# A change to a kernel

A Trainium2 kernel in raw Bass. Each change is traced through the code before it is run; then its result is given, and at the end why.

## The inputs

The reference program's inputs, by name, type and shape:

~~~text
x: float32 [16, 64, 128]
ctx_512: float32 [16, 64, 64]
itok_BxS2xS_0_7: int32 [16, 64, 64]
L0_xattn_proj_in: float32 [8, 256, 128]
L0_xattn_proj_out: float32 [8, 128, 256]
L0_ffn_w_gate: int32 [384, 128]
L0_ffn_w_up: int32 [384, 128]
L0_ffn_w_down: int32 [128, 384]
~~~

## The kernel

This version passes the check below.

~~~python
import concourse.bass as bass
from concourse import mybir
from contextlib import ExitStack
def xattn_ffn_program(
    nc: bass.Bass,
    x_tok: bass.AP,
    x_feat: bass.AP,
    ctx_kt: bass.AP,
    ids_kt: bass.AP,
    w_experts: bass.AP,
    w_ffn: bass.AP,
    out_feat: bass.AP,
):
    f32 = mybir.dt.float32
    f32r = mybir.dt.float32r
    i32 = mybir.dt.int32
    ALU = mybir.AluOpType
    ACT = mybir.ActivationFunctionType
    P = 128
    E = w_experts.shape[1]
    T = x_feat.shape[1]
    N = 512
    Q = N // 2
    HALVES = T // N
    TILES = T // P
    TPH = N // P
    STEPS = HALVES * E
    CH = w_experts.shape[2] // 2 // P
    M = STEPS * CH
    HR = 4
    LAG = 2
    MR = 3
    FC = w_ffn.shape[1] // 3 // P
    QUARTERS = T // Q
    K = QUARTERS * FC
    HI_BY_DVE = (K - 2, K - 1)
    BY_POOL = K // 2
    GROUPS = [range(0, 2), range(2, TPH), range(TPH, TILES), range(TILES, TILES + TPH),
              range(TILES + TPH, TILES + TPH + 2), range(TILES + TPH + 2, 2 * TILES)]
    BEHIND = 3
    OTHER_BANK = (1, 5)
    BY_DVE = [2, 2, 0, 0, 2, 0]
    WARM = 9
    EPS = 1e-5
    SCALE = 1.0 / 127.0
    with ExitStack() as ctx:
        def sb(name, shape, dt=f32):
            return ctx.enter_context(nc.sbuf_tensor(name, shape, dt))
        def bank(name):
            return ctx.enter_context(nc.psum_tensor(name, [P, N], f32))
        def sem(name):
            return ctx.enter_context(nc.semaphore(name))
        xt = sb("xt", [P, TILES, P])
        acc = sb("acc", [P, T])
        cw = sb("cw", [P, T])
        ids = sb("ids", [P, T], i32)
        we = sb("we", [P, E, 2 * CH * P])
        wf = sb("wf", [P, 3 * FC * P], i32)
        ident = sb("ident", [P, P])
        ones = sb("ones", [P, P], f32r)
        zero = sb("zero", [P, N], f32r)
        neg_half = sb("neg_half", [P, TPH])
        table = sb("table", [P, 1])
        stats = sb("stats", [P, 2 * TILES, 6])
        mv = sb("mv", [P, 2 * TILES, 2])
        veps = sb("veps", [P, 2 * TILES])
        rstd = sb("rstd", [P, 2 * TILES])
        shift = sb("shift", [P, 2 * TILES])
        xn = sb("xn", [P, 2 * TILES, P])
        nh = sb("nh", [P, 2 * T], f32r)
        nl = sb("nl", [P, 2 * T], f32r)
        weh = sb("weh", [P, E, 2 * CH * P], f32r)
        wel = sb("wel", [P, E, 2 * CH * P], f32r)
        wff = sb("wff", [P, 3 * FC * P])
        wfh = sb("wfh", [P, 3 * FC * P], f32r)
        wfl = sb("wfl", [P, 3 * FC * P], f32r)
        chl = sb("chl", [P, T], f32r)
        msk = sb("msk", [P, MR, N], f32r)
        gbc = sb("gbc", [P, 2, N])
        gated = sb("gated", [P, 2, N])
        hh = sb("hh", [P, HR, N], f32r)
        hl = sb("hl", [P, HR, N], f32r)
        sg = sb("sg", [P, HR, Q])
        prod = sb("prod", [P, HR, Q])
        fh = sb("fh", [P, K, Q], f32r)
        fl = sb("fl", [P, K, Q], f32r)
        res = sb("res", [P, T])
        hid = [bank(f"hid{i}") for i in range(HR)]
        outp = [bank(f"outp{i}") for i in range(2)]
        gate_ps = bank("gate_ps")
        tr_ps = bank("tr_ps")
        x0_in = [sem(f"x0_in{i}") for i in range(2)]
        x1_in = sem("x1_in")
        cw_in = [sem(f"cw_in{h}") for h in range(HALVES)]
        ids_in = [sem(f"ids_in{h}") for h in range(HALVES)]
        we_in = [sem(f"we_in{e}") for e in range(E)]
        wf_in = sem("wf_in")
        acc_in = sem("acc_in")
        zero_ready = sem("zero_ready")
        zeroed = sem("zeroed")
        ones_ready = sem("ones_ready")
        ident_ready = sem("ident_ready")
        stats_ready = sem("stats_ready")
        aggr_ready = sem("aggr_ready")
        veps_ready = sem("veps_ready")
        rstd_ready = sem("rstd_ready")
        shift_ready = sem("shift_ready")
        y_turned = sem("y_turned")
        n_turned = sem("n_turned")
        norm_ready = sem("norm_ready")
        norm_act_ready = sem("norm_act_ready")
        nh_ready = sem("nh_ready")
        nl_ready = sem("nl_ready")
        w_float = sem("w_float")
        w_hi = sem("w_hi")
        w_lo = sem("w_lo")
        chi_ready = sem("chi_ready")
        chl_ready = sem("chl_ready")
        mask_ready = sem("mask_ready")
        gate_done = sem("gate_done")
        gbc_ready = sem("gbc_ready")
        hid_done = sem("hid_done")
        hh_ready = sem("hh_ready")
        hl_ready = sem("hl_ready")
        out_done = sem("out_done")
        gated_ready = sem("gated_ready")
        acc_done = sem("acc_done")
        acc_last = sem("acc_last")
        up_done = sem("up_done")
        sg_ready = sem("sg_ready")
        prod_ready = sem("prod_ready")
        fh_ready = sem("fh_ready")
        fl_pool_ready = sem("fl_pool_ready")
        fl_ready = sem("fl_ready")
        down_done = sem("down_done")
        res_ready = sem("res_ready")
        stored = sem("stored")
        block = ctx.enter_context(nc.Block())
        def half(t, h):
            return t[:, h * N:(h + 1) * N]
        def quarter(t, q):
            return t[:, q * Q:(q + 1) * Q]
        def group_cols(g):
            return slice(GROUPS[g].start * P, GROUPS[g].stop * P)
        def group_bank(g):
            return gate_ps if g in OTHER_BANK else tr_ps
        def turned_tile(g, i):
            b = i - GROUPS[g].start
            return group_bank(g)[:, b * P:(b + 1) * P]
        def ffn_block(b):
            return slice(b * FC * P, (b + 1) * FC * P)
        @block.sync
        def _(sp):
            def load_routing(h):
                sp.dma_start(half(cw, h), half(ctx_kt, h)).then_inc(cw_in[h], 16)
                sp.dma_start(half(ids, h), half(ids_kt, h)).then_inc(ids_in[h], 16)
            def load_expert(e):
                sp.dma_start(we[:, e, :], w_experts[:, e, :]).then_inc(we_in[e], 16)
            for i in range(2):
                sp.dma_start(xt[:, 2 * i:2 * i + 2, :], x_tok[:, 2 * i:2 * i + 2, :]).then_inc(x0_in[i], 16)
            load_expert(0)
            load_expert(1)
            load_routing(0)
            load_expert(2)
            sp.dma_start(xt[:, TPH:TILES, :], x_tok[:, TPH:TILES, :]).then_inc(x1_in, 16)
            load_expert(3)
            sp.dma_start(acc[:, :], x_feat).then_inc(acc_in, 16)
            for e in range(4, E):
                load_expert(e)
            load_routing(1)
            sp.dma_start(wf[:, :], w_ffn).then_inc(wf_in, 16)
            for q in range(QUARTERS):
                sp.wait_ge(res_ready, q + 1)
                sp.dma_start(quarter(out_feat, q), quarter(res, q)).then_inc(stored, 16)
            sp.wait_ge(stored, 16 * QUARTERS)
        @block.gpsimd
        def _(pool):
            def lo_expert(e):
                pool.wait_ge(w_hi, e + 1)
                for parts in ((0, 1), (1, 2)) if e < 2 else ((0, 2),):
                    c = slice(parts[0] * CH * P, parts[1] * CH * P)
                    nc.gpsimd.tensor_tensor(wel[:, e, c], we[:, e, c], weh[:, e, c].bitcast(f32),
                                            ALU.subtract).then_inc(w_lo, parts[1] - parts[0])
            def lo_ffn(b):
                pool.wait_ge(w_float, b + 1)
                pool.wait_ge(w_hi, E + b + 1)
                c = ffn_block(b)
                nc.gpsimd.tensor_tensor(wfl[:, c], wff[:, c], wfh[:, c].bitcast(f32),
                                        ALU.subtract).then_inc(w_lo, 1)
            def reciprocal_root(g):
                pool.wait_ge(veps_ready, g + 1)
                r = slice(GROUPS[g].start, GROUPS[g].stop)
                nc.gpsimd.tensor_tensor(rstd[:, r], veps[:, r], neg_half[:, 0:len(GROUPS[g])],
                                        ALU.pow).then_inc(rstd_ready, 1)
            def accumulate(n, c=slice(0, N)):
                if n == 0:
                    pool.wait_ge(acc_in, 16)
                else:
                    pool.wait_ge(acc_done, n)
                pool.wait_ge(gated_ready, n + 1)
                a = half(acc, n // E)[:, c]
                nc.gpsimd.tensor_tensor(a, a, gated[:, n % 2, c], ALU.add).then_inc(acc_done, 1)
            def lo_prod(k):
                pool.wait_ge(fh_ready, k + 1)
                nc.gpsimd.tensor_tensor(fl[:, k, :], prod[:, k % HR, :], fh[:, k, :].bitcast(f32),
                                        ALU.subtract).then_inc(fl_pool_ready, 1)
            nc.gpsimd.memset(zero[:, :].bitcast(f32), 0.0).then_inc(zero_ready, 1)
            nc.gpsimd.memset(ident[:, :], 0.0).then_inc(zeroed, 1)
            nc.gpsimd.memset(neg_half[:, :], -0.5).then_inc(zeroed, 1)
            nc.gpsimd.memset(ones[:, :].bitcast(f32), 1.0).then_inc(ones_ready, 1)
            pool.wait_ge(zeroed, 2)
            nc.gpsimd.affine_select(out=ident[:, :], in_=ident[:, :], compare_op=ALU.not_equal, fill=1.0,
                                    base=0, pattern=[[-1, P]], channel_multiplier=1).then_inc(ident_ready, 1)
            reciprocal_root(0)
            reciprocal_root(1)
            for e in range(3):
                lo_expert(e)
            for n in range(STEPS - 1):
                if n + 3 < E:
                    lo_expert(n + 3)
                if E + 3 <= n < E + 6:
                    lo_ffn(n - E - 3)
                if n == 0:
                    reciprocal_root(2)
                accumulate(n, slice(0, N) if n < STEPS - 2 else slice(Q, N))
                if n == E:
                    reciprocal_root(3)
            reciprocal_root(4)
            lo_prod(0)
            reciprocal_root(5)
            for k in range(1, BY_POOL):
                lo_prod(k)
        @block.scalar
        def _(act):
            def hi_expert(e):
                act.wait_ge(we_in[e], 16)
                nc.scalar.activation(weh[:, e, :], we[:, e, :], ACT.Copy).then_inc(w_hi, 1)
            def hi_ffn(b):
                act.wait_ge(wf_in, 16)
                c = ffn_block(b)
                nc.scalar.activation(wff[:, c], wf[:, c], ACT.Copy).then_inc(w_float, 1)
                nc.scalar.activation(wfh[:, c], wf[:, c], ACT.Copy).then_inc(w_hi, 1)
            def normalise(g):
                act.wait_ge(shift_ready, g + 1)
                act.wait_ge(rstd_ready, g + 1)
                for i in GROUPS[g][BY_DVE[g]:]:
                    src = xt[:, i, :] if i < TILES else turned_tile(g, i)
                    nc.scalar.activation(xn[:, i, :], src, ACT.Identity, bias=shift[:, i:i + 1],
                                         scale=rstd[:, i:i + 1]).then_inc(norm_act_ready, 1)
            def hi_norm(g):
                act.wait_ge(n_turned, g + 1)
                c = group_cols(g)
                nc.scalar.activation(nh[:, c], group_bank(g)[:, 0:c.stop - c.start],
                                     ACT.Copy).then_inc(nh_ready, 1)
            def gate_copy(n):
                act.wait_ge(gate_done, n + 1)
                if n >= 2:
                    act.wait_ge(gated_ready, n - 1)
                nc.scalar.activation(gbc[:, n % 2, :], gate_ps[:, :], ACT.Copy).then_inc(gbc_ready, 1)
            def hi_hidden(m):
                act.wait_ge(hid_done, m + 1)
                if m >= HR:
                    act.wait_ge(out_done, m - HR + 1)
                nc.scalar.activation(hh[:, m % HR, :], hid[m % HR][:, :], ACT.Relu).then_inc(hh_ready, 1)
            def silu(k):
                act.wait_ge(up_done, k + 1)
                if k >= HR:
                    act.wait_ge(prod_ready, k - HR + 1)
                nc.scalar.activation(sg[:, k % HR, :], hid[k % HR][:, 0:Q], ACT.Silu,
                                     scale=SCALE).then_inc(sg_ready, 1)
            def hi_prod(k):
                act.wait_ge(prod_ready, k + 1)
                nc.scalar.activation(fh[:, k, :], prod[:, k % HR, :], ACT.Copy).then_inc(fh_ready, 1)
            act.wait_ge(ones_ready, 1)
            nc.scalar.activation(table[:, :], ones[:, 0:1].bitcast(f32), ACT.Silu)
            hi_expert(0)
            hi_expert(1)
            hi_norm(0)
            hi_norm(1)
            for m in range(M):
                if m == 8:
                    normalise(2)
                if m == 12:
                    hi_norm(2)
                if m == 24:
                    normalise(3)
                if m == 28:
                    hi_norm(3)
                hi_hidden(m)
                if m == 0:
                    hi_expert(2)
                if m % CH:
                    n = m // CH
                    if n >= 1:
                        gate_copy(n - 1)
                    if n + 3 < E:
                        hi_expert(n + 3)
                    if E <= n + 1 < E + 3:
                        hi_ffn(n + 1 - E)
            gate_copy(STEPS - 1)
            silu(0)
            silu(1)
            hi_prod(0)
            silu(2)
            hi_prod(1)
            silu(3)
            hi_prod(2)
            silu(4)
            hi_norm(4)
            normalise(5)
            hi_prod(3)
            silu(5)
            hi_prod(4)
            hi_norm(5)
            hi_prod(5)
            silu(6)
            for k in range(7, K):
                silu(k)
                if k - 1 not in HI_BY_DVE:
                    hi_prod(k - 1)
        @block.vector
        def _(dve):
            def layernorm_stats(g):
                if g >= BEHIND:
                    dve.wait_ge(y_turned, g - BEHIND + 1)
                else:
                    dve.wait_ge((*x0_in, x1_in)[g], 16)
                for i in GROUPS[g]:
                    src = xt[:, i, :] if i < TILES else turned_tile(g, i)
                    nc.vector.bn_stats(stats[:, i, :], src).then_inc(stats_ready, 1)
                for i in GROUPS[g]:
                    dve.wait_ge(stats_ready, i + 1)
                    nc.vector.bn_aggr(mv[:, i, :], stats[:, i, :]).then_inc(aggr_ready, 1)
                dve.wait_ge(aggr_ready, GROUPS[g].stop)
                r = slice(GROUPS[g].start, GROUPS[g].stop)
                nc.vector.tensor_scalar(veps[:, r], mv[:, r, 1], EPS, None, ALU.add).then_inc(veps_ready, 1)
            def normalise(g):
                dve.wait_ge(rstd_ready, g + 1)
                r = slice(GROUPS[g].start, GROUPS[g].stop)
                nc.vector.scalar_tensor_tensor(out=shift[:, r], in0=mv[:, r, 0], scalar=-1.0, in1=rstd[:, r],
                                               op0=ALU.mult, op1=ALU.mult).then_inc(shift_ready, 1)
                for i in GROUPS[g][:BY_DVE[g]]:
                    src = xt[:, i, :] if i < TILES else turned_tile(g, i)
                    nc.vector.tensor_scalar(xn[:, i, :], src, mv[:, i, 0:1], rstd[:, i:i + 1],
                                            ALU.subtract, ALU.mult).then_inc(norm_ready, 1)
            def lo_norm(g):
                dve.wait_ge(nh_ready, g + 1)
                c = group_cols(g)
                nc.vector.tensor_tensor(nl[:, c], group_bank(g)[:, 0:c.stop - c.start], nh[:, c].bitcast(f32),
                                        ALU.subtract).then_inc(nl_ready, 1)
            def split_routing(h):
                dve.wait_ge(cw_in[h], 16)
                nc.vector.tensor_copy(half(chl, h), half(cw, h)).then_inc(chi_ready, 1)
                dve.wait_ge(chi_ready, h + 1)
                low = half(chl, h)[P // 2:P, :]
                nc.vector.tensor_tensor(low, half(cw, h)[P // 2:P, :], low.bitcast(f32),
                                        ALU.subtract).then_inc(chl_ready, 1)
            def mask(n):
                h = n // E
                if n % E == 0:
                    dve.wait_ge(ids_in[h], 16)
                    dve.wait_ge(chl_ready, h + 1)
                if n >= MR:
                    dve.wait_ge(gate_done, n - MR + 1)
                nc.vector.scalar_tensor_tensor(out=msk[:, n % MR, :], in0=half(ids, h), scalar=float(n % E),
                                               in1=half(chl, h).bitcast(f32),
                                               op0=ALU.is_equal, op1=ALU.mult).then_inc(mask_ready, 1)
            def lo_hidden(m):
                dve.wait_ge(hh_ready, m + 1)
                nc.vector.scalar_tensor_tensor(out=hl[:, m % HR, :], in0=hid[m % HR][:, :], scalar=0.0,
                                               in1=hh[:, m % HR, :].bitcast(f32),
                                               op0=ALU.max, op1=ALU.subtract).then_inc(hl_ready, 1)
            def apply_gate(n, c=slice(0, N)):
                dve.wait_ge(out_done, CH * (n + 1))
                dve.wait_ge(gbc_ready, n + 1)
                if n >= 2:
                    dve.wait_ge(acc_done, n - 1)
                nc.vector.tensor_tensor(gated[:, n % 2, c], outp[n % 2][:, c], gbc[:, n % 2, c],
                                        ALU.mult).then_inc(gated_ready, 1)
            def accumulate(n, c):
                a = half(acc, n // E)[:, c]
                nc.vector.tensor_tensor(a, a, gated[:, n % 2, c], ALU.add).then_inc(acc_last, 1)
            def multiply(k):
                dve.wait_ge(sg_ready, k + 1)
                if k >= HR:
                    if k - HR < BY_POOL:
                        dve.wait_ge(fl_pool_ready, k - HR + 1)
                    else:
                        dve.wait_ge(fl_ready, k - HR - BY_POOL + 1)
                nc.vector.tensor_tensor(prod[:, k % HR, :], hid[k % HR][:, Q:N], sg[:, k % HR, :],
                                        ALU.mult).then_inc(prod_ready, 1)
            def lo_prod(k):
                if k in HI_BY_DVE:
                    dve.wait_ge(prod_ready, k + 1)
                    nc.vector.tensor_copy(fh[:, k, :], prod[:, k % HR, :]).then_inc(fh_ready, 1)
                dve.wait_ge(fh_ready, k + 1)
                nc.vector.tensor_tensor(fl[:, k, :], prod[:, k % HR, :], fh[:, k, :].bitcast(f32),
                                        ALU.subtract).then_inc(fl_ready, 1)
            def finish(q):
                dve.wait_ge(down_done, FC * (q + 1))
                nc.vector.scalar_tensor_tensor(out=quarter(res, q), in0=outp[q % 2][:, 0:Q],
                                               scalar=SCALE * SCALE, in1=quarter(acc, q),
                                               op0=ALU.mult, op1=ALU.add).then_inc(res_ready, 1)
            left, right = slice(0, Q), slice(Q, N)
            layernorm_stats(0)
            layernorm_stats(1)
            normalise(0)
            normalise(1)
            lo_norm(0)
            lo_norm(1)
            split_routing(0)
            for m in range(M):
                if m == 4:
                    layernorm_stats(2)
                if m == 7:
                    normalise(2)
                if m == 9:
                    split_routing(1)
                if m == 13:
                    lo_norm(2)
                if m == 20:
                    layernorm_stats(3)
                if m == 23:
                    normalise(3)
                if m == 29:
                    lo_norm(3)
                lo_hidden(m)
                if m % CH == 0:
                    mask(m // CH)
                elif m >= 3:
                    apply_gate((m - 3) // CH)
            apply_gate(STEPS - 1, left)
            dve.wait_ge(acc_done, STEPS - 2)
            dve.wait_ge(gated_ready, STEPS - 1)
            accumulate(STEPS - 2, left)
            apply_gate(STEPS - 1, right)
            dve.wait_ge(acc_last, 1)
            dve.wait_ge(gated_ready, STEPS)
            accumulate(STEPS - 1, left)
            dve.wait_ge(acc_done, STEPS - 1)
            dve.wait_ge(gated_ready, STEPS + 1)
            accumulate(STEPS - 1, right)
            multiply(0)
            layernorm_stats(4)
            multiply(1)
            layernorm_stats(5)
            multiply(2)
            normalise(4)
            multiply(3)
            normalise(5)
            multiply(4)
            lo_norm(4)
            multiply(5)
            lo_norm(5)
            multiply(6)
            for k in range(7, K):
                multiply(k)
                lo_prod(k - 1)
                if k in (8, 9):
                    finish(k - 8)
            lo_prod(K - 1)
            finish(2)
            finish(3)
        @block.tensor
        def _(pe):
            def warm_up():
                pe.wait_ge(zero_ready, 1)
                for _ in range(WARM):
                    nc.tensor.matmul(outp[1][:, :], zero[:, 0:P], zero[:, :], start=True, stop=True)
            def turn_norm(g):
                if g == 0:
                    pe.wait_ge(ident_ready, 1)
                elif g == 2:
                    pe.wait_ge(nl_ready, 1)
                if BY_DVE[g]:
                    pe.wait_ge(norm_ready, sum(BY_DVE[:g + 1]))
                if BY_DVE[g] < len(GROUPS[g]):
                    pe.wait_ge(norm_act_ready, GROUPS[g].stop - sum(BY_DVE[:g + 1]))
                for i in GROUPS[g]:
                    last = nc.tensor.transpose(turned_tile(g, i), xn[:, i, :], ident[:, :])
                last.then_inc(n_turned, 1)
            def turn_y(g):
                if g in OTHER_BANK:
                    pe.wait_ge(gbc_ready, STEPS)
                else:
                    pe.wait_ge(nl_ready, g)
                if g == BEHIND:
                    pe.wait_ge(acc_done, E)
                else:
                    pe.wait_ge(acc_last, g - BEHIND + 1)
                for i in GROUPS[g]:
                    c = (i - TILES) * P
                    last = nc.tensor.transpose(turned_tile(g, i), acc[:, c:c + P], ident[:, :])
                last.then_inc(y_turned, 1)
            def gate(n):
                if n == 0:
                    pe.wait_ge(ones_ready, 1)
                    pe.wait_ge(nl_ready, 2)
                else:
                    pe.wait_ge(gbc_ready, n)
                pe.wait_ge(mask_ready, n + 1)
                nc.tensor.matmul(gate_ps[:, :], ones[:, :], msk[:, n % MR, :],
                                 start=True, stop=True).then_inc(gate_done, 1)
            def by_hi(dst, wh, wl, xh, start=True):
                nc.tensor.matmul(dst, wh, xh, start=start, stop=False)
                nc.tensor.matmul(dst, wl, xh, start=False, stop=False)
            def by_lo(dst, wh, xl, stop=True):
                return nc.tensor.matmul(dst, wh, xl, start=False, stop=stop)
            def first_products_by_quarters():
                pe.wait_ge(w_lo, 1)
                for q in range(2):
                    pe.wait_ge(nh_ready, q + 1)
                    for m in range(CH):
                        w = slice(m * P, (m + 1) * P)
                        by_hi(quarter(hid[m], q), weh[:, 0, w], wel[:, 0, w], quarter(nh, q))
                        if m == 0:
                            pe.wait_ge(nl_ready, q + 1)
                        last = by_lo(quarter(hid[m], q), weh[:, 0, w], quarter(nl, q))
                        if q == 1:
                            last.then_inc(hid_done, 1)
            def first_product(m):
                n, c = m // CH, m % CH
                h, e = n // E, n % E
                if c == 0 and h == 0:
                    pe.wait_ge(w_lo, 2 * e + 1)
                if c == 0 and e == 0:
                    pe.wait_ge(nh_ready, BEHIND)
                if m >= HR:
                    pe.wait_ge(hl_ready, m - HR + 1)
                w = slice(c * P, (c + 1) * P)
                by_hi(hid[m % HR][:, :], weh[:, e, w], wel[:, e, w], half(nh, h))
                if c == 0 and e == 0:
                    pe.wait_ge(nl_ready, BEHIND)
                by_lo(hid[m % HR][:, :], weh[:, e, w], half(nl, h)).then_inc(hid_done, 1)
            def second_product(m):
                n, c = m // CH, m % CH
                e = n % E
                if c == 0 and n < E:
                    pe.wait_ge(w_lo, 2 * e + 2)
                if c == 0 and n >= 2:
                    pe.wait_ge(gated_ready, n - 1)
                pe.wait_ge(hh_ready, m + 1)
                w = slice((CH + c) * P, (CH + c + 1) * P)
                by_hi(outp[n % 2][:, :], weh[:, e, w], wel[:, e, w], hh[:, m % HR, :], start=(c == 0))
                pe.wait_ge(hl_ready, m + 1)
                by_lo(outp[n % 2][:, :], weh[:, e, w], hl[:, m % HR, :],
                      stop=(c == CH - 1)).then_inc(out_done, 1)
            def gate_up(k):
                q, c = k // FC, k % FC
                if k == 0:
                    pe.wait_ge(w_lo, 2 * E + 3)
                if k < HR:
                    pe.wait_ge(hl_ready, M - HR + k + 1)
                else:
                    pe.wait_ge(prod_ready, k - HR + 1)
                if c == 0:
                    pe.wait_ge(nh_ready, BEHIND + max(1, q))
                    pe.wait_ge(nl_ready, BEHIND + max(1, q))
                xh, xl = (quarter(t, QUARTERS + q) for t in (nh, nl))
                for b in range(2):
                    w = slice((b * FC + c) * P, (b * FC + c + 1) * P)
                    dst = quarter(hid[k % HR], b)
                    by_hi(dst, wfh[:, w], wfl[:, w], xh)
                    last = by_lo(dst, wfh[:, w], xl)
                last.then_inc(up_done, 1)
            def down(k):
                q, c = k // FC, k % FC
                if c == 0:
                    if q == 0:
                        pe.wait_ge(gated_ready, STEPS - 1)
                    elif q == 1:
                        pe.wait_ge(gated_ready, STEPS + 1)
                    else:
                        pe.wait_ge(res_ready, q - 1)
                w = slice((2 * FC + c) * P, (2 * FC + c + 1) * P)
                dst = outp[q % 2][:, 0:Q]
                pe.wait_ge(fh_ready, k + 1)
                by_hi(dst, wfh[:, w], wfl[:, w], fh[:, k, :], start=(c == 0))
                if k < BY_POOL:
                    pe.wait_ge(fl_pool_ready, k + 1)
                else:
                    pe.wait_ge(fl_ready, k - BY_POOL + 1)
                by_lo(dst, wfh[:, w], fl[:, k, :], stop=(c == FC - 1)).then_inc(down_done, 1)
            warm_up()
            turn_norm(0)
            turn_norm(1)
            first_products_by_quarters()
            for m in range(CH, M + LAG):
                if m == 12:
                    turn_norm(2)
                if m == 20:
                    turn_y(3)
                if m == 28:
                    turn_norm(3)
                if m < M:
                    first_product(m)
                second_product(m - LAG)
                if m % CH == 0:
                    gate(m // CH - 1)
            gate_up(0)
            gate_up(1)
            gate_up(2)
            turn_y(4)
            gate_up(3)
            turn_y(5)
            gate_up(4)
            gate_up(5)
            down(0)
            turn_norm(4)
            down(1)
            gate_up(6)
            down(2)
            turn_norm(5)
            gate_up(7)
            gate_up(8)
            down(3)
            down(4)
            down(5)
            for k in range(9, K):
                gate_up(k)
            for k in range(6, K):
                down(k)
def kernel(x, ctx_512, itok_BxS2xS_0_7, L0_xattn_proj_in, L0_xattn_proj_out,
           L0_ffn_w_gate, L0_ffn_w_up, L0_ffn_w_down):
    import numpy as np
    import concourse.bacc as bacc
    from concourse import mybir
    from concourse.bass_utils import run_bass_kernel_spmd
    P = 128
    x = np.asarray(x)
    B, S, D = x.shape
    T = B * S
    win, wout = np.asarray(L0_xattn_proj_in), np.asarray(L0_xattn_proj_out)
    E, HID, _ = win.shape
    CH = HID // P
    rows = x.reshape(T, D)
    w_experts = np.concatenate(
        [win.transpose(2, 0, 1), wout.reshape(E, D, CH, P).transpose(3, 0, 2, 1).reshape(P, E, CH * D)], axis=2)
    down = np.asarray(L0_ffn_w_down).T
    w_ffn = np.concatenate(
        [np.asarray(L0_ffn_w_gate).T, np.asarray(L0_ffn_w_up).T,
         down.reshape(-1, P, D).transpose(1, 0, 2).reshape(P, -1)], axis=1)
    def choices_first(a):
        a = np.asarray(a).transpose(1, 0, 2).reshape(-1, T)
        return np.concatenate([a, a], axis=0)
    arrays = {
        "x_tok": rows.reshape(T // P, P, D).transpose(1, 0, 2),
        "x_feat": rows.T,
        "ctx_kt": choices_first(ctx_512),
        "ids_kt": choices_first(itok_BxS2xS_0_7),
        "w_experts": w_experts,
        "w_ffn": w_ffn,
    }
    arrays = {k: np.ascontiguousarray(v) for k, v in arrays.items()}
    nc = bacc.Bacc("TRN2", target_bir_lowering=False, num_devices=1)
    ins = [nc.dram_tensor(k, v.shape, mybir.dt.from_np(v.dtype), kind="ExternalInput").ap()
           for k, v in arrays.items()]
    out = nc.dram_tensor("out_feat", (D, T), mybir.dt.float32, kind="ExternalOutput").ap()
    xattn_ffn_program(nc, *ins, out)
    r = run_bass_kernel_spmd(nc, [arrays], core_ids=[0])
    return np.ascontiguousarray(r.results[0]["out_feat"].T).reshape(B, S, D)
~~~

## The check

Each version is built for the chip and then run in the instruction-level simulator with its race detector on. The run must end, and the outputs must be finite and agree with the reference within bounds. A version can fail by a data race, a semaphore race, a deadlock, NaN or inf, wrong values, a read of memory that it has not written, or a refusal by the build. The simulator fills memory that was never written with NaN and refuses most reads of bytes that still belong to an earlier tile.

## Change 1, to the kernel above

~~~diff
--- before.py
+++ after.py
@@ -33,13 +33,14 @@
     FC = w_ffn.shape[1] // 3 // P
     QUARTERS = T // Q
     K = QUARTERS * FC
-    HI_BY_DVE = (K - 2, K - 1)
-    BY_POOL = K // 2
+    HI_BY_DVE = (K - 1,)
+    BY_POOL = (0, 1, 2, 3, 4, 5, 7, 9)
     GROUPS = [range(0, 2), range(2, TPH), range(TPH, TILES), range(TILES, TILES + TPH),
               range(TILES + TPH, TILES + TPH + 2), range(TILES + TPH + 2, 2 * TILES)]
     BEHIND = 3
     OTHER_BANK = (1, 5)
     BY_DVE = [2, 2, 0, 0, 2, 0]
+    ROUTING_AT = 5
     WARM = 9
     EPS = 1e-5
     SCALE = 1.0 / 127.0
@@ -149,6 +150,12 @@
             return group_bank(g)[:, b * P:(b + 1) * P]
         def ffn_block(b):
             return slice(b * FC * P, (b + 1) * FC * P)
+        def lo_taken(engine, k):
+            by_pool = sum(1 for j in BY_POOL if j <= k)
+            if k in BY_POOL:
+                engine.wait_ge(fl_pool_ready, by_pool)
+            else:
+                engine.wait_ge(fl_ready, k + 1 - by_pool)
         @block.sync
         def _(sp):
             def load_routing(h):
@@ -160,8 +167,8 @@
                 sp.dma_start(xt[:, 2 * i:2 * i + 2, :], x_tok[:, 2 * i:2 * i + 2, :]).then_inc(x0_in[i], 16)
             load_expert(0)
             load_expert(1)
+            load_expert(2)
             load_routing(0)
-            load_expert(2)
             sp.dma_start(xt[:, TPH:TILES, :], x_tok[:, TPH:TILES, :]).then_inc(x1_in, 16)
             load_expert(3)
             sp.dma_start(acc[:, :], x_feat).then_inc(acc_in, 16)
@@ -181,6 +188,12 @@
                     c = slice(parts[0] * CH * P, parts[1] * CH * P)
                     nc.gpsimd.tensor_tensor(wel[:, e, c], we[:, e, c], weh[:, e, c].bitcast(f32),
                                             ALU.subtract).then_inc(w_lo, parts[1] - parts[0])
+            def lo_routing(h):
+                pool.wait_ge(acc_done, ROUTING_AT + 1)
+                pool.wait_ge(chi_ready, h + 1)
+                low = half(chl, h)[P // 2:P, :]
+                nc.gpsimd.tensor_tensor(low, half(cw, h)[P // 2:P, :], low.bitcast(f32),
+                                        ALU.subtract).then_inc(chl_ready, 1)
             def lo_ffn(b):
                 pool.wait_ge(w_float, b + 1)
                 pool.wait_ge(w_hi, E + b + 1)
@@ -197,6 +210,8 @@
                     pool.wait_ge(acc_in, 16)
                 else:
                     pool.wait_ge(acc_done, n)
+                if n == ROUTING_AT + 1:
+                    pool.wait_ge(chl_ready, HALVES)
                 pool.wait_ge(gated_ready, n + 1)
                 a = half(acc, n // E)[:, c]
                 nc.gpsimd.tensor_tensor(a, a, gated[:, n % 2, c], ALU.add).then_inc(acc_done, 1)
@@ -223,30 +238,37 @@
                 if n == 0:
                     reciprocal_root(2)
                 accumulate(n, slice(0, N) if n < STEPS - 2 else slice(Q, N))
+                if n == ROUTING_AT:
+                    lo_routing(1)
                 if n == E:
                     reciprocal_root(3)
             reciprocal_root(4)
-            lo_prod(0)
             reciprocal_root(5)
-            for k in range(1, BY_POOL):
+            for k in BY_POOL:
                 lo_prod(k)
         @block.scalar
         def _(act):
             def hi_expert(e):
                 act.wait_ge(we_in[e], 16)
                 nc.scalar.activation(weh[:, e, :], we[:, e, :], ACT.Copy).then_inc(w_hi, 1)
+            def float_ffn(b):
+                act.wait_ge(wf_in, 16)
+                c = ffn_block(b)
+                nc.scalar.activation(wff[:, c], wf[:, c], ACT.Copy).then_inc(w_float, 1)
             def hi_ffn(b):
                 act.wait_ge(wf_in, 16)
                 c = ffn_block(b)
-                nc.scalar.activation(wff[:, c], wf[:, c], ACT.Copy).then_inc(w_float, 1)
                 nc.scalar.activation(wfh[:, c], wf[:, c], ACT.Copy).then_inc(w_hi, 1)
-            def normalise(g):
+            def hi_routing(h):
+                act.wait_ge(cw_in[h], 16)
+                nc.scalar.activation(half(chl, h), half(cw, h), ACT.Copy).then_inc(chi_ready, 1)
+            def normalise(g, j):
                 act.wait_ge(shift_ready, g + 1)
                 act.wait_ge(rstd_ready, g + 1)
-                for i in GROUPS[g][BY_DVE[g]:]:
-                    src = xt[:, i, :] if i < TILES else turned_tile(g, i)
-                    nc.scalar.activation(xn[:, i, :], src, ACT.Identity, bias=shift[:, i:i + 1],
-                                         scale=rstd[:, i:i + 1]).then_inc(norm_act_ready, 1)
+                i = GROUPS[g][j]
+                src = xt[:, i, :] if i < TILES else turned_tile(g, i)
+                nc.scalar.activation(xn[:, i, :], src, ACT.Identity, bias=shift[:, i:i + 1],
+                                     scale=rstd[:, i:i + 1]).then_inc(norm_act_ready, 1)
             def hi_norm(g):
                 act.wait_ge(n_turned, g + 1)
                 c = group_cols(g)
@@ -277,26 +299,30 @@
             hi_expert(1)
             hi_norm(0)
             hi_norm(1)
+            hi_expert(2)
             for m in range(M):
-                if m == 8:
-                    normalise(2)
+                n = m // CH
+                if 7 <= m < 7 + TPH:
+                    normalise(2, m - 7)
                 if m == 12:
                     hi_norm(2)
-                if m == 24:
-                    normalise(3)
+                if 23 <= m < 23 + TPH:
+                    normalise(3, m - 23)
                 if m == 28:
                     hi_norm(3)
                 hi_hidden(m)
-                if m == 0:
-                    hi_expert(2)
                 if m % CH:
-                    n = m // CH
                     if n >= 1:
                         gate_copy(n - 1)
                     if n + 3 < E:
                         hi_expert(n + 3)
-                    if E <= n + 1 < E + 3:
-                        hi_ffn(n + 1 - E)
+                    if E - 1 <= n < E + 2:
+                        float_ffn(n + 1 - E)
+                else:
+                    if n == ROUTING_AT:
+                        hi_routing(1)
+                    if E <= n < E + 3:
+                        hi_ffn(n - E)
             gate_copy(STEPS - 1)
             silu(0)
             silu(1)
@@ -304,14 +330,15 @@
             silu(2)
             hi_prod(1)
             silu(3)
+            normalise(5, 0)
+            normalise(5, 1)
+            hi_norm(4)
+            silu(4)
             hi_prod(2)
-            silu(4)
-            hi_norm(4)
-            normalise(5)
+            hi_norm(5)
+            silu(5)
             hi_prod(3)
-            silu(5)
             hi_prod(4)
-            hi_norm(5)
             hi_prod(5)
             silu(6)
             for k in range(7, K):
@@ -320,17 +347,20 @@
                     hi_prod(k - 1)
         @block.vector
         def _(dve):
-            def layernorm_stats(g):
+            def layernorm_stats(g, part=None):
                 if g >= BEHIND:
                     dve.wait_ge(y_turned, g - BEHIND + 1)
                 else:
                     dve.wait_ge((*x0_in, x1_in)[g], 16)
-                for i in GROUPS[g]:
+                tiles = GROUPS[g] if part is None else GROUPS[g][2 * part:2 * part + 2]
+                for i in tiles:
                     src = xt[:, i, :] if i < TILES else turned_tile(g, i)
                     nc.vector.bn_stats(stats[:, i, :], src).then_inc(stats_ready, 1)
-                for i in GROUPS[g]:
+                for i in tiles:
                     dve.wait_ge(stats_ready, i + 1)
                     nc.vector.bn_aggr(mv[:, i, :], stats[:, i, :]).then_inc(aggr_ready, 1)
+                if part == 0:
+                    return
                 dve.wait_ge(aggr_ready, GROUPS[g].stop)
                 r = slice(GROUPS[g].start, GROUPS[g].stop)
                 nc.vector.tensor_scalar(veps[:, r], mv[:, r, 1], EPS, None, ALU.add).then_inc(veps_ready, 1)
@@ -383,10 +413,7 @@
             def multiply(k):
                 dve.wait_ge(sg_ready, k + 1)
                 if k >= HR:
-                    if k - HR < BY_POOL:
-                        dve.wait_ge(fl_pool_ready, k - HR + 1)
-                    else:
-                        dve.wait_ge(fl_ready, k - HR - BY_POOL + 1)
+                    lo_taken(dve, k - HR)
                 nc.vector.tensor_tensor(prod[:, k % HR, :], hid[k % HR][:, Q:N], sg[:, k % HR, :],
                                         ALU.mult).then_inc(prod_ready, 1)
             def lo_prod(k):
@@ -408,56 +435,56 @@
             normalise(1)
             lo_norm(0)
             lo_norm(1)
-            split_routing(0)
             for m in range(M):
-                if m == 4:
-                    layernorm_stats(2)
+                if m in (3, 4):
+                    layernorm_stats(2, m - 3)
                 if m == 7:
                     normalise(2)
-                if m == 9:
-                    split_routing(1)
                 if m == 13:
                     lo_norm(2)
-                if m == 20:
-                    layernorm_stats(3)
+                if m in (20, 21):
+                    layernorm_stats(3, m - 20)
                 if m == 23:
                     normalise(3)
                 if m == 29:
                     lo_norm(3)
                 lo_hidden(m)
+                if m == 0:
+                    split_routing(0)
                 if m % CH == 0:
                     mask(m // CH)
                 elif m >= 3:
                     apply_gate((m - 3) // CH)
-            apply_gate(STEPS - 1, left)
             dve.wait_ge(acc_done, STEPS - 2)
             dve.wait_ge(gated_ready, STEPS - 1)
             accumulate(STEPS - 2, left)
-            apply_gate(STEPS - 1, right)
+            apply_gate(STEPS - 1, left)
             dve.wait_ge(acc_last, 1)
             dve.wait_ge(gated_ready, STEPS)
             accumulate(STEPS - 1, left)
+            apply_gate(STEPS - 1, right)
             dve.wait_ge(acc_done, STEPS - 1)
             dve.wait_ge(gated_ready, STEPS + 1)
             accumulate(STEPS - 1, right)
+            layernorm_stats(4)
             multiply(0)
-            layernorm_stats(4)
+            layernorm_stats(5)
             multiply(1)
-            layernorm_stats(5)
+            normalise(4)
+            normalise(5)
             multiply(2)
-            normalise(4)
             multiply(3)
-            normalise(5)
+            lo_norm(4)
             multiply(4)
-            lo_norm(4)
             multiply(5)
             lo_norm(5)
             multiply(6)
             for k in range(7, K):
                 multiply(k)
-                lo_prod(k - 1)
-                if k in (8, 9):
-                    finish(k - 8)
+                if k - 1 not in BY_POOL:
+                    lo_prod(k - 1)
+                if k in (9, 10):
+                    finish(k - 9)
             lo_prod(K - 1)
             finish(2)
             finish(3)
@@ -576,10 +603,7 @@
                 dst = outp[q % 2][:, 0:Q]
                 pe.wait_ge(fh_ready, k + 1)
                 by_hi(dst, wfh[:, w], wfl[:, w], fh[:, k, :], start=(c == 0))
-                if k < BY_POOL:
-                    pe.wait_ge(fl_pool_ready, k + 1)
-                else:
-                    pe.wait_ge(fl_ready, k - BY_POOL + 1)
+                lo_taken(pe, k)
                 by_lo(dst, wfh[:, w], fl[:, k, :], stop=(c == FC - 1)).then_inc(down_done, 1)
             warm_up()
             turn_norm(0)
@@ -599,18 +623,18 @@
                     gate(m // CH - 1)
             gate_up(0)
             gate_up(1)
+            turn_y(4)
             gate_up(2)
-            turn_y(4)
+            turn_y(5)
             gate_up(3)
-            turn_y(5)
             gate_up(4)
             gate_up(5)
             down(0)
             turn_norm(4)
+            turn_norm(5)
             down(1)
             gate_up(6)
             down(2)
-            turn_norm(5)
             gate_up(7)
             gate_up(8)
             down(3)
~~~

### Trace

1. Hunks in order.
 - Constants: `HI_BY_DVE` becomes `(K - 1,)`, `BY_POOL` a tuple, `ROUTING_AT = 5` is new. `lo_taken` turns block k into a count on `fl_pool_ready` or `fl_ready`.
 - SP: `load_expert(2)` before `load_routing(0)`.
 - GpSimd: `lo_routing` (`chl`, `chi_ready`, `chl_ready`), an extra wait in `accumulate`, tail order.
 - ScalarE: `float_ffn` apart from `hi_ffn`; `hi_routing`; `normalise(g, j)` one tile a call; `hi_expert(2)` before the loop; tail reordered.
 - VectorE: `layernorm_stats` in parts; `split_routing(0)` after `lo_hidden(0)`, `split_routing(1)` gone; last accumulates, tail and `finish` places moved.
 - TensorE: `lo_taken(pe, k)`; `turn_y(4)`, `turn_y(5)`, `turn_norm(5)` earlier.

2. Sizes. The inputs' 16 * 64 = 1024 rows, with N = 512 and P = 128, give TILES=8, TPH=4, HALVES=2. The schedule (`turn_norm(2)` at 12 before half 1; `finish` places) fits E=8, CH=2, STEPS=16, M=32, FC=3, K=12. The shapes themselves come from the caller; these values are used below.

3. `lo_taken` counts. Is any count off? For k=0..5, `fl_pool_ready` 1..6. k=6: six pool blocks, `fl_ready` 1. k=7: `fl_pool_ready` 7. k=8: `fl_ready` 9-7=2. k=9: `fl_pool_ready` 8. k=10: 11-8=3. k=11: 4. VectorE runs `lo_prod` for 6, 8, 10, then `lo_prod(K - 1)`: four increments in that order. GpSimd runs `for k in BY_POOL`: eight, ascending. All match.

4. `fh_ready` has two incrementers. ScalarE's loop gives `hi_prod(6)`..`hi_prod(10)`, so 11 increments with 0..5 earlier; VectorE gives the 12th. Could the 12th stand in for one of ScalarE's? VectorE's `lo_prod(10)` waits `fh_ready` 11 before `lo_prod(11)` copies, so every ScalarE increment has landed. Order is fixed.

5. Half 1 of `chl`. ScalarE at m=10 (`m % CH` zero, n=5) waits `cw_in[1]`, writes all 128 rows, `chi_ready` to 2. Can that increment meet VectorE's wait for 1? ScalarE's `hi_hidden(10)` needs `hid_done` 11; `first_product(10)` waits `hl_ready` 7; `lo_hidden(6)` issues after VectorE has passed its own `chi_ready` wait. No. GpSimd waits `chi_ready` 2, hence ScalarE's write. Operands are SBUF f32 and f32r on rows 64..127, the same kinds as its `wel` subtraction, no PSUM.

6. `chl_ready`: VectorE makes 1, GpSimd makes 2. GpSimd's comes after `acc_done` 6, so after `gated_ready` 6, so after VectorE's `mask(0)` waited for 1. `mask(8)` at m=16 waits 2. Does a cycle form? `accumulate(5)` needs `apply_gate(5)`, at m=13 ((13-3)//2). That precedes m=16, and ScalarE's m=10 needs nothing later. SP has no wait before these loads. The chain closes forward.

7. `split_routing(0)` inside m=0. `mask(0)` follows it directly; `gate(0)` comes after `second_product(0)`, needing `hh` and `hl` 1, both earlier than the split. `first_product(2)` and `(3)` have m<HR and need no later `hl`. No cycle.

8. ScalarE weights. `hi_expert(2)` then 3 at m=1 through 7 at m=9: `w_hi` 1..8 in order. `float_ffn(0..2)` at m=15,17,19; `hi_ffn(0..2)` at m=16,18,20: `w_hi` 9..11. GpSimd's `lo_ffn` waits both counts, `w_lo` ends at 16+3=19, which is `2 * E + 3`.

9. Split statistics. g=2: m=3 takes tiles 4,5 after `x1_in`; m=4 takes 6,7, waits `aggr_ready` 8, makes `veps_ready` 3. GpSimd's `reciprocal_root(2)` stands before `accumulate(0)`; VectorE's first wait on that is `apply_gate(2)` at m=7, after m=4. ScalarE's `normalise(2, 0)` at m=7 waits `shift_ready` 3, which VectorE raises at m=7 before `lo_hidden(7)`; only `hh` 7 is needed to get there. Tiles end at m=10, before `turn_norm(2)` waits `norm_act_ready` 4 at m=12.
 For g=3: `turn_y(3)` at m=20 waits `acc_done` 8 (gate at m=17). Tiles 8,9 at m=20, 10,11 at m=21, `veps_ready` 4. GpSimd reaches `reciprocal_root(3)` after `accumulate(8)` and blocks till m=21; `apply_gate(9)` at m=21 needs only `acc_done` 8, and `normalise(3)` at 23 follows. ScalarE reads `tr_ps` at 23..26; `turn_norm(3)` waits 12-4=8 increments. Bank `tr_ps` has one user at a time.

10. Last accumulates. `accumulate(14, left)` reads `gated[0]` after `gated_ready` 15 and `acc_done` 14. `apply_gate(15, left)` writes `gated[1]`, last read by `accumulate(13)`, `acc_done` 14. `accumulate(15, left)` waits `acc_last` 1 and `gated_ready` 16; the right half waits `acc_done` 15 and 17. So every same-engine read after write here has its semaphore; the Trainium skill's VectorE page says that its drain gives no visibility. `turn_y(4)` reads columns 512..767 after `acc_last` 2, `turn_y(5)` columns 768..1023 after 3.

11. Tail, is there a cycle? VectorE's `layernorm_stats(4)` needs `turn_y(4)`, behind only `gate_up(0)` and `(1)`, which need `hl_ready` 29, 30. `multiply(0)` needs `silu(0)`. `layernorm_stats(5)` needs `turn_y(5)` after `gate_up(2)`. GpSimd does roots 4 and 5 back to back, feeding `normalise(4)` and `normalise(5)`. `multiply(2)`, `multiply(3)` need `silu(3)` from `gate_up(3)`, which asks `nh_ready` 4. ScalarE's `normalise(5, 0)`, `(5, 1)` wait `shift_ready` 6, issued before `multiply(2)`.

12. Then `lo_norm(4)` needs `hi_norm(4)`, so `turn_norm(4)`, after `gate_up(4)`, `gate_up(5)` (`prod_ready` 1, 2) and `down(0)` (`fh_ready` 1, pool block 0 after root 5). All are earlier. `turn_norm(4)` wants `norm_ready` 6; `turn_norm(5)` wants 16-6=10, and ScalarE gives 4+4+2. `multiply(5)` needs `silu(5)`, after `hi_norm(5)`: no VectorE item after `multiply(4)` is required. `gate_up(6)` wants `prod_ready` 3 and `nl_ready` 5; `multiply(6)` follows `hi_prod(5)`, whose `prod_ready` 6 is already made.

13. Loop k=7..11. k=7: `gate_up(7)` after `down(2)`; `lo_prod(6)` waits ScalarE's `hi_prod(6)`. k=9: `down(5)` needs pool block 5, `gate_up(9)` `nl_ready` 6; `finish(0)` waits `down_done` 3. k=10: `multiply(10)` waits `fl_ready` 1, made at k=7; `finish(1)` waits 6, already before `gate_up(9)`. k=11: `multiply(11)` overwrites slot 3 after pool block 7. `down(6)` waits `res_ready` 1, `down(9)` 2.

14. PSUM banks. The Trainium skill's PSUM page forbids two engines in one bank and quadrant. `tr_ps`: `normalise(4)` on VectorE, then PE by `norm_ready` 6, ScalarE by `n_turned` 5, VectorE by `nh_ready` 5. `gate_ps`: `gbc_ready` 16, `y_turned` 3, `shift_ready` 6, `norm_act_ready` 10, `n_turned` 6, `nh_ready` 6. `outp[0]` and `outp[1]` alternate under `res_ready`. Each hand-over has a wait.

15. Weighing. No place fails. The riskiest new access is GpSimd's in-place write of `chl` half 1, closed by `pool.wait_ge(chi_ready, h + 1)` before it and `dve.wait_ge(chl_ready, h + 1)` in `mask` after it. The forecast is that the version passes.

Verdict before the run: it passes the check (chance of passing: 93 in 100).

### Result

The version passed the check.

## Why change 1 passed

A near version failed with a data race:

~~~text
RaceCondition: Serialization hazard (Pool instruction with Q7 core 4 reading SBUF partitions 64-79 then Pool instruction with Q7 core 0 reading SBUF partitions 64-79): the earlier instruction is Pool instruction #29 and engine Pool is only synchronized with Pool instructions through #28 when the current instruction issues; two Q7 cores both reading, or both writing, the same 16 SBUF partitions at the same time can corrupt data and hang the Pool engine (seen on trn2 hardware). Make the Pool engine wait for the earlier instruction's completion before it issues the current one.
Earlier instruction:
[cut]
~~~

From that version to this one:

~~~diff
--- before.py
+++ after.py
@@ -41,4 +41,5 @@
     OTHER_BANK = (1, 5)
     BY_DVE = [2, 2, 0, 0, 2, 0]
+    ROUTING_AT = 5
     WARM = 9
     EPS = 1e-5
@@ -189,4 +190,5 @@
                                             ALU.subtract).then_inc(w_lo, parts[1] - parts[0])
             def lo_routing(h):
+                pool.wait_ge(acc_done, ROUTING_AT + 1)
                 pool.wait_ge(chi_ready, h + 1)
                 low = half(chl, h)[P // 2:P, :]
@@ -209,4 +211,6 @@
                 else:
                     pool.wait_ge(acc_done, n)
+                if n == ROUTING_AT + 1:
+                    pool.wait_ge(chl_ready, HALVES)
                 pool.wait_ge(gated_ready, n + 1)
                 a = half(acc, n // E)[:, c]
@@ -235,5 +239,5 @@
                     reciprocal_root(2)
                 accumulate(n, slice(0, N) if n < STEPS - 2 else slice(Q, N))
-                if n == 5:
+                if n == ROUTING_AT:
                     lo_routing(1)
                 if n == E:
@@ -316,5 +320,5 @@
                         float_ffn(n + 1 - E)
                 else:
-                    if n == 5:
+                    if n == ROUTING_AT:
                         hi_routing(1)
                     if E <= n < E + 3:
~~~

The weak place is GpSimd's `lo_routing(1)`. Its operands are `half(chl, h)[P // 2:P, :]` and the matching half of `cw`, which start at partition 64. Q7 cores are counted from the operand's start, so core 0 serves partitions 64-79 there. In the full-height `accumulate(5)` just before, those partitions belong to core 4. The order of the Pool queue alone does not make one core wait for another.

`pool.wait_ge(acc_done, ROUTING_AT + 1)` waits for 6, the completion of `accumulate(5)`. After it, `pool.wait_ge(chl_ready, HALVES)` in `accumulate(6)` waits for `lo_routing(1)`; no Pool instruction stands between.

The near version had neither wait, only `chi_ready`, which ScalarE and VectorE raise. Its message names core 4 and then core 0 on partitions 64-79, with Pool synchronized only through #28. Likely #29 is `accumulate(5)`: it had waited for `accumulate(4)`, and at n = 5 no other Pool instruction precedes it in the trip. Removing only the second wait is not run.

The Trainium skill's GPSIMD page supports the base: consecutive Pool instructions are no barrier between cores.

The trace in hindsight. No step tests the hazard that decided the case. Step 5 checks operand dtypes and memory for rows 64..127, not the core shift. Step 6 uses `acc_done` 6 only for the order of `chl_ready`, and step 15 closes the access by `chi_ready` and `mask`, leaving out both Pool waits that protect it.

Step 9, "only `hh` 7 is needed to get there", is false: VectorE also passes `rstd_ready` 3, and `gbc_ready` 2 and `out_done` 4 in `apply_gate(1)`. Step 9, "needs only `acc_done` 8", is false too: `apply_gate(9)` also waits `out_done` 20 and `gbc_ready` 10. Step 11 is false for `multiply(2)`: it waits `sg_ready` 3, so `silu(2)` from `gate_up(2)`, and only `multiply(3)` needs `silu(3)`. None of the three makes a cycle.

The pass settles the deadlock and bank doubts of steps 9 to 14 for the simulator.

To carry over. When an operation on partitions 64 to 127 moves to GpSimd among full-height ones, check that a wait on the completion of the Pool instruction ahead of it, or an explicit drain, stands before it, and that a wait on its own completion, or an explicit drain, stands before the next full-height one, since its cores are counted from the operand's start partition.
